# A change to a kernel

A Trainium2 kernel in raw Bass. Each change is traced through the code before it is run; then its result is given, and at the end why.

## The inputs

The reference program's inputs, by name, type and shape:

~~~text
x: float32 [2, 1024, 256]
cond_1024: float32 [2, 256]
L0_cond_w_q: float32 [256, 256]
L0_cond_b_q: float32 [256]
L0_cond_w_k: float32 [256, 256]
L0_cond_b_k: float32 [256]
L0_cond_w_v: float32 [256, 256]
L0_cond_b_v: float32 [256]
L0_cond_w_o: float32 [256, 256]
L0_cond_b_o: float32 [256]
L0_cond_w_f1: float32 [256, 1024]
L0_cond_b_f1: float32 [1024]
L0_cond_w_f2: float32 [1024, 256]
L0_cond_b_f2: float32 [256]
L0_cond_w_ada: float32 [256, 1536]
L0_cond_b_ada: float32 [1536]
~~~

## The kernel

This version passes the check below. Parts that the changes do not touch are left out, as marked.

~~~python
import math
from contextlib import ExitStack
import numpy as np
import concourse.bass as bass
from concourse import mybir
F32 = mybir.dt.float32
F16 = mybir.dt.float16
I32 = mybir.dt.int32
ALU = mybir.AluOpType
ACT = mybir.ActivationFunctionType
AX_X = mybir.AxisListType.X
P = 128
B, S, D, H, FF = 2, 1024, 256, 16, 1024
HD = D // H
KD = D // P
KF = FF // P
TILES = B * S // P
TB = TILES // B
CH = 2
HG = 4
RING = 3
QW = 512
GROUPS = B * (S // QW) * (H // HG)
KT = S // P
KTU = 2
UNITS = GROUPS * KT * KTU
SUMS_LAG = 2
UT = QW // P
LAYER_UNITS = TILES // UT
LAST_ROWS = UT * (LAYER_UNITS - 1)
EPS = 1e-7
EPS2 = EPS * EPS
MAX_TANH = float(np.float32(1.0 - 1e-5))
A = math.atanh(MAX_TANH)
def _beta(a, b):
    return math.exp(math.lgamma(a) + math.lgamma(b) - math.lgamma(a + b))
C = _beta(HD / 2, 0.5) / _beta(D / 2, 0.5)
assert C * C > H and A * A / math.sqrt(HD) < 60
SH1, SC1, G1, SH2, SC2, G2 = range(6)
def _atanh_series():
    w = (0.5 - 0.5 * np.cos(np.pi * (np.arange(2000) + 0.5) / 2000)) * 9 / 49
    fit = np.polynomial.chebyshev.Chebyshev.fit(w, np.arctanh(np.sqrt(w)) / np.sqrt(w), 4)
    return [float(c) for c in fit.convert(kind=np.polynomial.Polynomial).coef]
ATANH = _atanh_series()
def group(g):
    n = H // HG
    return g // (2 * n), g // n % 2, g % n
def key_tile_order():
    first = [(g, kt) for part in (range(0, 4), range(4, 6), range(6, KT)) for g in range(2) for kt in part]
    return first + [(g, kt) for g in range(2, GROUPS) for kt in range(KT)]
ORDER = key_tile_order()
LAST = [ORDER.index((g, KT - 1)) for g in range(GROUPS)]
def timeline():
    fill = {}
    def put(unit, *jobs):
        for job in jobs:
            fill.setdefault(int(unit), []).append(job)
# ... lines 58 to 67 left out
        for kind, later in PROJ_STEPS:
# ... lines 69 to 71 left out
    def layers(v, n, d):
        for kind, each, later in LAYER_STEPS:
            for i, m in enumerate(later):
                put(n + m * d, (kind, each * v + i))
# ... lines 76 to 95 left out
EARLY = (
    (0, ("parts", 3)), (13, ("qkT", 6)), (13, ("qkT", 7)),
    (2, ("x_stats", 1)), (9, ("x_norm", 1)), (22, ("x_rstd", 1)))
PROJ_AT = (22, 46, 76, 100)
PROJ_STEPS = (
    ("u", 0), ("u_sq", 2), ("uT", 2), ("za", 5), ("zv", 5), ("zb", 7), ("split", 7), ("parts", 12))
QKT_STEPS = (21, 23)
LAYERS_AT = (72, 138, 201)
LAYERS_PACE = (1.0, 1.0, 0.9)
LAYER_STEPS = (
# ... lines 106 to 108 left out
    ("ffF", 2, (41, 43)), ("end", 1, (39,)), ("end_y", 1, (43,)), ("end_sq", 4, (49, 50, 51, 52)),
    ("end_norm", 1, (52,)), ("end_tanh", 1, (56,)))
ACC_STEPS = (6, 9)
ON_POOL = 1
TIMELINE = timeline()
SCORES, SUMS = 2, 6
BANKS = {
    "ada": lambda n: {0: SUMS, 5: SUMS + 1}.get(n, SCORES + n - 1),
    "foldT": lambda n: SUMS + n % 2, "foldF": lambda n: SUMS + n, "foldP": lambda n: SUMS, "foldB": lambda n: SUMS,
    "uT": lambda n: 0, "za": lambda n: 1, "zv": lambda n: 0, "zb": lambda n: SUMS + 1 if n < 4 else 1,
    "qT": lambda n: SCORES + 2 * (n % 2) if n < 6 else 0, "kT": lambda n: SCORES + 1 + 2 * (n % 2) if n < 6 else 1,
    "accT": lambda n: n % 2, "oT": lambda n: n % 2, "y": lambda n: n % 2, "u2T": lambda n: n % 2,
    "ffG": lambda n: n % 2, "ffF": lambda n: n % 2,
}
EARLY_TILES = {"u_first": range(0, CH), "u_rest": range(CH, TB)}
TOKEN_STEPS = ("x_rstd", "u_first", "u_rest", "u_sq", "x1_rstd", "mid", "mid_tanh", "u2_norm", "end", "end_norm",
               "end_tanh")
def uses_of_banks():
    at, count = {}, [0] * 8
    for kind, n in TIMELINE:
        for key in ("kT", "qT") if kind == "qkT" else (kind,):
            if key in BANKS:
                bank = BANKS[key](n)
                at[key, n] = (bank, count[bank])
                count[bank] += 1
    return at, count
BANK_USE, BANK_USES = uses_of_banks()
def build(nc, x, cond_t, w_ada, b_ada, w_qkv, b_qkv, w_o, b_o, w_f1, b_f1, b_f1_cols, w_f2, b_f2, out):
    with ExitStack() as ctx:
        def sb(name, shape, dt=F32):
            return ctx.enter_context(nc.sbuf_tensor(name, shape, dt))
        def sem(name):
            return ctx.enter_context(nc.semaphore(name))
        x_sb = sb("x_sb", [P, TILES, D])
        qT = sb("qT", [P, B, H // 2, S], F16)
        kT = sb("kT", [P, B, H // 2, S], F16)
        v1 = sb("v1", [P, TILES, H, HD + 1])
        probs = sb("probs", [P, RING, HG, QW])
        attn0 = sb("attn0", [P, TB, D])
        accT = sb("accT", [P, QW])
        wo_sb = sb("wo_sb", [P, KD, D])
        fg = sb("fg", [P, KD, 2 * D])
        fg_row = sb("fg_row", [P, 2 * D])
        wqkv_sb = sb("wqkv_sb", [P, KD, 3 * D])
        bqkv_sb = sb("bqkv_sb", [P, 3 * D])
        bo_sb = sb("bo_sb", [P, D])
        b2_sb = sb("b2_sb", [P, D])
        mods = sb("mods", [P, B, 6, D])
        identf = sb("identf", [P, P])
        ident = sb("ident", [P, P], F16)
        proj = sb("proj", [P, 4608])
        lay = sb("lay", [P, 2, UT, D])
        small = sb("small", [P, 698])
        u_two = proj[:, 0:512].rearrange("p (t d) -> p t d", t=CH)
        uT = proj[:, 512:1024].rearrange("p (t k m) -> p t k m", t=CH, k=KD)
        z = proj[:, 1024:2560].rearrange("p (t n) -> p t n", t=CH)
        sq = proj[:, 2560:4096].rearrange("p (t n) -> p t n", t=CH)
        q_parts = proj[:, 2560:3584].bitcast(F16).rearrange("p (h s e) -> p h s e", s=4, e=HD)
        k_parts = proj[:, 3584:4608].bitcast(F16).rearrange("p (h s e) -> p h s e", s=4, e=HD)
        q_used = qT[:].bitcast(F32)[:, 0, :, 0:D]
        sq_early = lay[:].rearrange("p i t d -> p (i t d)")[:, 0:CH * 3 * D].rearrange("p (t n) -> p t n", t=CH)
        sqs = [sq_early if c < TB // CH else sq for c in range(TILES // CH)]
        y_sb, x1 = q_used[:, 0:UT], q_used[:, UT:2 * UT]
        u2 = lay[:, 0]
        v_used = v1[:, 0:TB].rearrange("p t h e -> p (t h e)")[:, 0:UT * D]
        tTs = [lay[:, 1].rearrange("p t (k m) -> p t k m", k=KD)] + \
            [v_used.rearrange("p (t k m) -> p t k m", t=UT, k=KD)] * (LAYER_UNITS - 1)
        gz = lay[:, 1]
        pr = probs[:].rearrange("p r h q -> p (r h q)")
        w2w1 = pr[:, 0:4096].rearrange("p (f n) -> p f n", f=KF)
        b1_sb = pr[:, 4096:4096 + FF]
        ada_sb = qT[:, 1].rearrange("p h s -> p (h s)").bitcast(F32)[:, 0:3072].rearrange("p (k n) -> p k n", k=KD)
        k_later = kT[:, 1].rearrange("p h s -> p (h s)").bitcast(F32)
        u_batch = k_later[:, 0:TB * D].rearrange("p (t d) -> p t d", d=D)
        bada_sb = k_later[:, TB * D:TB * D + 6 * D]
        w1_sb = attn0[:].rearrange("p t d -> p (t d)").rearrange("p (k n) -> p k n", k=KD)
        attn1 = kT[:, 0].rearrange("p h s -> p (h s)").bitcast(F32)[:, 0:TB * D].rearrange("p (t d) -> p t d", d=D)
        attn = [attn0[:], attn1]
        dump = mods[:, 0, SH1:SC1 + 1]
        def u_of(c):
            return u_batch[:, CH * c:CH * (c + 1)] if CH * c < TB else u_two
        at = [0]
        def cols(n):
            at[0] += n
            return small[:, at[0] - n:at[0]]
# ... lines 194 to 212 left out
        wk_ps = ctx.enter_context(nc.psum_tensor("wk_ps", [P, 2, 512], F32))
        sc_ps = ctx.enter_context(nc.psum_tensor("sc_ps", [P, 2, 2, QW], F32))
        acc_ps = ctx.enter_context(nc.psum_tensor("acc_ps", [P, 2, QW], F32))
# ... lines 216 to 220 left out
        ld_qkv, ld_bqkv, ld_o, ld_bo = sem("ld_qkv"), sem("ld_bqkv"), sem("ld_o"), sem("ld_bo")
        ld_f1, ld_f2, ld_b1, ld_b1c, ld_b2 = sem("ld_f1"), sem("ld_f2"), sem("ld_b1"), sem("ld_b1c"), sem("ld_b2")
        consts = sem("consts")
        bank_full = [sem(f"bank{i}_full") for i in range(8)]
        bank_free = [sem(f"bank{i}_free") for i in range(8)]
        u_ready = sem("u_ready")
        usq_ready = sem("usq_ready")
        zsq_ready = sem("zsq_ready")
        parts_ready = sem("parts_ready")
        values_ready = sem("values_ready")
        sums_zeroed = sem("sums_zeroed")
        scores_ready = sem("scores_ready")
        probs_ready = sem("probs_ready")
        sums_done = sem("sums_done")
        acc_ready = sem("acc_ready")
        gy_ready = sem("gy_ready")
        y_ready = sem("y_ready")
        ysq_ready = sem("ysq_ready")
        u2_ready, u2sq_ready = sem("u2_ready"), sem("u2sq_ready")
# ... lines 240 to 253 left out
        r1_ready = sem("r1_ready")
        dve_chain, pool_chain, act_chain = sem("dve_chain"), sem("pool_chain"), sem("act_chain")
        block = ctx.enter_context(nc.Block())
        def full(eng, key, n):
            bank, use = BANK_USE[key, n]
            eng.wait_ge(bank_full[bank], use + 1)
            return banks[bank], bank_free[bank]
        def drained(eng, key, n):
            bank, use = BANK_USE[key, n]
            eng.wait_ge(bank_free[bank], use + 1)
        def on_pool(kind, n):
            if kind in ("x_rstd", "u_first", "u_rest", "u_sq"):
                return (kind, n) != ("x_rstd", 0)
            return kind in TOKEN_STEPS and n < ON_POOL
        def token_step(work, kind, n):
            eng, mark, link, ts, mul, add = work.eng, work.mark, work.link, work.ts, work.mul, work.add
            def mobius_norm():
                link(ts(s12, s12, EPS2, ALU.max))
                work.rsqrt(rs12, s12, ts12)
                mark(ts(r_, r_, A, ALU.mult, 1.0, ALU.min))
                link(mul(n_, s2, r_s2))
                mul(tanh_in, n_, r_).then_inc(norm_ready, 1)
            def mobius_factors(x2, tanhs):
                mark(ts(b_, x2, -1.0, ALU.mult, 1.0, ALU.add))
                mark(ts(p_, s3, 2.0, ALU.mult))
                eng.wait_ge(tanh_ready, tanhs)
                link(mul(al, tanh_out, r_s2))
                mark(mul(y2, al, al))
# ... lines 282 to 289 left out
            if kind in ("x_rstd", "x1_rstd"):
                eng.wait_ge(logs_ready, n + 1 if kind == "x_rstd" else B + n + 1)
                st, rstd = ((stats[:, TB * n:TB * (n + 1)], x_rstd[:, TB * n:TB * (n + 1)]) if kind == "x_rstd"
                            else (st1, rstd1))
# ... lines 294 to 302 left out
            elif kind in ("u_first", "u_rest"):
                tiles = slice(EARLY_TILES[kind].start, EARLY_TILES[kind].stop)
                eng.wait_ge(usq_ready, tiles.stop)
                work.clip(ru[:, tiles], usq[:, tiles], clip_t[:, tiles]).then_inc(ru_ready, 1)
            elif kind == "u_sq":
                eng.wait_ge(usq_ready, CH * (n + 1))
                drained(eng, "zb", n - 1)
                work.clip(ru[:, 0:CH], usq[:, 0:CH], clip_t[:, 0:CH]).then_inc(ru_ready, 1)
            elif kind == "mid":
                eng.wait_ge(ysq_ready, UT * (2 * n + 1))
                mobius_norm()
            elif kind == "mid_tanh":
                eng.wait_ge(dots_ready, 3 * n + 1)
                mobius_factors(x_n2[:, UT * n:UT * (n + 1)], 2 * n + 1)
            elif kind == "u2_norm":
                eng.wait_ge(u2sq_ready, UT * (n + 1))
                if n == 0:
                    eng.wait_ge(b1sq_ready, 1)
                link(work.clip(r2, usq2, clip2_t))
                eng.wait_ge(dots_ready, 3 * n + 2)
                mark(mul(d2, d2, r2))
                link(mul(r22, r2, r2))
# ... lines 325 to 331 left out
            elif kind == "end_norm":
                eng.wait_ge(ysq_ready, UT * (2 * n + 2))
                mobius_norm()
            elif kind == "end_tanh":
                eng.wait_ge(dots_ready, 3 * n + 3)
                mobius_factors(n2_1, 2 * n + 2)
        @block.sync
        def _(sp):
            sp.dma_start(x_sb[:, 0:4], x[:, 0:4]).then_inc(ld_x[0], 16)
            sp.dma_start(cond_sb, cond_t).then_inc(ld_cond, 16)
            for i in range(3):
                sp.dma_start(ada_sb[:, :, 512 * i:512 * (i + 1)], w_ada[:, :, 512 * i:512 * (i + 1)]
                             ).then_inc(ld_ada[i], 16)
            sp.dma_start(wqkv_sb[:], w_qkv).then_inc(ld_qkv, 16)
            sp.dma_start(w1_sb, w_f1).then_inc(ld_f1, 16)
            sp.dma_start(w2w1[:, :, 0:D], w_f2).then_inc(ld_f2, 16)
            for i in range(2, 4):
                sp.dma_start(x_sb[:, 4 * i:4 * i + 4], x[:, 4 * i:4 * i + 4]).then_inc(ld_x[i], 16)
            sp.dma_start(wo_sb[:], w_o).then_inc(ld_o, 16)
            for kind, n in TIMELINE:
                if kind == "end_tanh":
                    sp.wait_ge(out_ready, n + 1)
                    sp.dma_start(out[:, UT * n:UT * (n + 1)], u2).then_inc(stored, 16)
            sp.wait_ge(stored, 16 * LAYER_UNITS)
        @block.gpsimd
        def _(pool):
            n = 0
            for t in (identf, ident):
                pool.memset(t[:], 0.0).then_inc(pool_chain, 1)
                n += 1
                pool.wait_ge(pool_chain, n)
                pool.affine_select(out=t[:], in_=t[:], compare_op=ALU.not_equal, fill=1.0, base=0,
                                   pattern=[[-1, P]], channel_multiplier=1).then_inc(consts, 1)
            pool.memset(v1[:, :, :, HD:HD + 1], 1.0).then_inc(consts, 1)
            pool.memset(part_sum, 1.0 / 32).then_inc(consts, 1)
            work = Work(pool, pool_chain, spare=pool_spare)
            work.count = n
            for kind, n in TIMELINE:
                if on_pool(kind, n):
                    token_step(work, kind, n)
                elif kind == "x1_norm":
                    pool.wait_ge(stats_ready, n + 1)
                    if n:
                        pool.wait_ge(stored, 16 * n)
                    less_mean = [work.mark(work.ts(u2[:, t], x1[:, t], st1[:, t, 0:1], ALU.subtract))
                                 for t in range(UT)]
                    for t in range(UT):
                        work.after(less_mean[t])
                        work.mul(u2[:, t], u2[:, t], mods[:, UT * n // TB, SC2]).then_inc(centred_ready, 1)
                elif kind == "parts":
                    pool.wait_ge(heads_ready, n + 1)
                    f = ss[:, 0:CH * 3 * H].rearrange("p (t h) -> p t h", t=CH)
                    values = [work.tt(v1[:, CH * n + t, :, 0:HD],
                                      z[:, t, 2 * D:3 * D].rearrange("p (h e) -> p h e", e=HD),
                                      f[:, t, 2 * H:3 * H].unsqueeze(2).to_broadcast([P, H, HD]), ALU.mult)
                              for t in range(CH)]
                    work.mark(values[0])
                    values[1].then_inc(values_ready, 1)
        @block.scalar
        def _(act):
            act.dma_start(x_sb[:, 4:8], x[:, 4:8]).then_inc(ld_x[1], 16)
            act.dma_start(bada_sb, b_ada.partition_broadcast(P)).then_inc(ld_bada, 16)
            act.dma_start(bqkv_sb[:], b_qkv.partition_broadcast(P)).then_inc(ld_bqkv, 16)
            act.dma_start(b1c_sb, b_f1_cols).then_inc(ld_b1c, 16)
            act.dma_start(b1_sb, b_f1.partition_broadcast(P)).then_inc(ld_b1, 16)
            act.dma_start(bo_sb[:], b_o.partition_broadcast(P)).then_inc(ld_bo, 16)
            act.dma_start(b2_sb[:], b_f2.partition_broadcast(P)).then_inc(ld_b2, 16)
            def square(a, junk, total):
                return act.activation(junk, a, ACT.Square, accum_out=total)
            def copy(o, key, n):
                bank, freed = full(act, key, n)
                if o.dtype == F16:
                    bank = bank.bitcast(F16)
                if len(o.shape) == 3:
                    bank = bank.rearrange("p (h m) -> p h m", m=o.shape[2])
                act.activation(o, bank, ACT.Copy).then_inc(freed, 1)
            tanhs = 0
            for kind, n in TIMELINE:
                if kind in ("u_first", "u_rest"):
                    for t in EARLY_TILES[kind]:
                        act.wait_ge(u_ready, t + 1)
                        square(u_batch[:, t], lay[:, t // UT, t % UT], usq[:, t:t + 1]).then_inc(usq_ready, 1)
                elif kind == "u_sq":
                    act.wait_ge(u_ready, CH * (n + 1))
                    for t in range(CH):
                        square(u_two[:, t], sq[:, 0, D * t:D * (t + 1)], usq[:, t:t + 1]).then_inc(usq_ready, 1)
                elif kind == "uT" and CH * n < TB:
                    copy(uT.rearrange("p t k m -> p (t k m)"), kind, n)
                elif kind == "foldT":
                    copy(w2w1[:, 2 * n:2 * n + 2, D:2 * D], kind, n)
                elif kind == "foldF":
                    copy(fg[:, n], kind, n)
                elif kind == "foldP":
                    copy(b1_parts, kind, n)
                    act.wait_ge(ld_b1, 16)
                    square(b1_sb, b1_sb, b1_n2).then_inc(b1sq_ready, 1)
                elif kind == "foldB":
                    copy(fg_row[:], kind, n)
                elif kind == "split":
                    if n == 0:
                        act.wait_ge(usq_ready, TB)
                    if sqs[n] is sq:
                        full(act, "qT", CH * n - 1)
                    for t in range(CH):
                        drained(act, ("zv", "zb")[t], n)
                        act.activation(sqs[n][:, t], z[:, t], ACT.Square).then_inc(zsq_ready, 1)
                elif kind == "qkT" and n < TB:
                    copy(kT[:, 0, :, P * n:P * (n + 1)], "kT", n)
                    copy(qT[:, 0, :, P * n:P * (n + 1)], "qT", n)
                elif kind == "exp":
                    kt = n // KTU
                    act.wait_ge(scores_ready, n + 1)
                    if n % KTU == 0 and kt >= RING:
                        act.wait_ge(sums_done, kt - RING + 1)
                    act.activation(probs[:, kt % RING, 2 * (n % 2):2 * (n % 2) + 2], sc_ps[:, n % 2],
                                   ACT.Exp, scale=1.0 / math.sqrt(HD)).then_inc(probs_ready, 1)
                elif kind == "mid_sq" and n == LAST_ROWS:
                    v = n // UT
                    for t in range(UT):
                        drained(act, "y", 2 * v + t // 2)
                        square(y_sb[:, t], gz[:, t], s1[:, t:t + 1])
                    act.wait_ge(gy_ready, 2 * v + 1)
# ... lines 454 to 456 left out
                elif kind == "acc":
                    act.wait_ge(sums_done, LAST[n] + 1)
                    if n:
                        full(act, "accT", n - 1)
                    act.activation(accT[:], acc_ps[:, n % 2], ACT.Copy).then_inc(acc_ready, 1)
                elif kind == "x1" and n == LAYER_UNITS - 1:
# ... lines 463 to 483 left out
        def _(pe):
            def take(key, n):
                bank, use = BANK_USE[key, n]
                if use:
                    pe.wait_ge(bank_free[bank], use)
                return banks[bank], bank_full[bank]
            def product(o, lhs, rhs):
                for k in range(KD):
                    mm = pe.matmul(o, lhs(k), rhs(k), start=(k == 0), stop=(k == KD - 1))
                return mm
            def turn(bank, tiles):
                i = 0
                for tile in tiles:
                    for k in range(KD):
                        mm = pe.transpose(bank[:, P * i:P * (i + 1)], tile[:, P * k:P * (k + 1)], identf[:])
                        i += 1
                return mm
            for kind, n in TIMELINE:
                if kind == "ada":
# ... lines 503 to 507 left out
                    product(bank, lambda k: cond_sb[:, k, n // 3:n // 3 + 1].to_broadcast([P, P]),
                            lambda k: ada_sb[:, k, 512 * (n % 3):512 * (n % 3 + 1)]).then_inc(filled, 1)
                elif kind == "foldT":
                    if n == 0:
                        pe.wait_ge(ld_f1, 16)
                    bank, filled = take(kind, n)
                    for f in range(2 * n, 2 * n + 2):
                        for k in range(KD):
                            i = 2 * (f % 2) + k
                            mm = pe.transpose(bank[:, P * i:P * (i + 1)], w1_sb[:, k, P * f:P * (f + 1)], identf[:])
                    mm.then_inc(filled, 1)
                elif kind == "foldF":
                    bank, filled = take(kind, n)
# ... lines 521 to 526 left out
                    if n:
                        drained(pe, "foldF", 0)
                        mm = pe.transpose(bank[:, D:D + P], fg[:, 0, D + P:2 * D], identf[:])
                    mm.then_inc(filled, 1)
                elif kind == "foldP":
                    bank, filled = take(kind, n)
                    pe.wait_ge(ld_b1c, 16)
                    for f in range(KF):
                        j = f % 4
                        mm = pe.matmul(bank[32 * j:32 * (j + 1)], b1c_sb[:, f:f + 1].to_broadcast([P, 32]), w2w1[:, f],
                                       start=(f < 4), stop=(f >= 4), tile_position=(0, 32 * j))
                    mm.then_inc(filled, 1)
                elif kind == "foldB":
                    drained(pe, "foldP", n)
                    bank, filled = take(kind, n)
                    pe.matmul(bank, part_sum.to_broadcast([P, P]), b1_parts, start=True, stop=True
                              ).then_inc(filled, 1)
                elif kind == "uT":
                    bank, filled = take(kind, n)
                    pe.wait_ge(u_ready, CH * (n + 1))
                    if n == 0:
                        pe.wait_ge(consts, 4)
                    turn(bank, [u_of(n)[:, t] for t in range(CH)]).then_inc(filled, 1)
                elif kind == "za":
                    if n == 0:
                        pe.wait_ge(ld_qkv, 16)
                    drained(pe, "uT", n)
                    bank, filled = take("za", n)
                    product(bank, lambda k: uT[:, 0, k], lambda k: wqkv_sb[:, k, 0:2 * D]).then_inc(filled, 1)
                elif kind == "zv":
                    bank, filled = take("zv", n)
                    for t in range(CH):
                        mm = product(bank[:, D * t:D * (t + 1)], lambda k: uT[:, t, k],
                                     lambda k: wqkv_sb[:, k, 2 * D:3 * D])
                    mm.then_inc(filled, 1)
                elif kind == "zb":
                    bank, filled = take("zb", n)
                    product(bank, lambda k: uT[:, 1, k], lambda k: wqkv_sb[:, k, 0:2 * D]).then_inc(filled, 1)
                elif kind == "qkT":
                    pe.wait_ge(parts_ready, n // CH + 1)
                    for parts, key in ((k_parts, "kT"), (q_parts, "qT")):
                        bank, filled = take(key, n)
                        for h in range(H // 2):
                            h0 = H * (n % CH) + 2 * h
                            mm = pe.transpose(bank.bitcast(F16)[:, P * h:P * (h + 1)],
                                              parts[:, h0:h0 + 2].rearrange("p h s e -> p (h s e)"), ident[:])
                        mm.then_inc(filled, 1)
                elif kind == "exp":
                    g, kt = ORDER[n // KTU]
                    b, qh, hg = group(g)
                    if n == 0:
                        for i in range(SCORES, SUMS):
                            pe.wait_ge(bank_free[i], BANK_USES[i])
                    if n % KTU == 0 and hg == 0:
                        if qh == 0:
                            drained(pe, "kT", TB * b + kt)
                        if kt == 0:
                            for t in range(UT):
                                drained(pe, "qT", TB * b + UT * qh + t)
                    if n >= 2:
                        pe.wait_ge(probs_ready, n - 1)
                    for j in range(2):
                        rows = slice(64 * j, 64 * (j + 1))
                        mm = pe.matmul(sc_ps[:, n % 2, j], kT[rows, b, 2 * hg + n % 2, P * kt:P * (kt + 1)],
                                       qT[rows, b, 2 * hg + n % 2, QW * qh:QW * (qh + 1)], start=True, stop=True,
                                       tile_position=(64 * j, 0))
                    mm.then_inc(scores_ready, 1)
                elif kind == "sums":
                    g, kt = ORDER[n]
                    b, _, hg = group(g)
                    pe.wait_ge(probs_ready, KTU * (n + 1))
                    if n == 0:
                        pe.wait_ge(sums_zeroed, 1)
                    if kt == 0 and g >= 2:
                        pe.wait_ge(acc_ready, g - 1)
                    if g in (0, GROUPS // 2) and kt % CH == 0:
                        pe.wait_ge(values_ready, (TB * b + kt) // CH + 1)
                    for j in range(HG):
                        mm = pe.matmul(acc_ps[32 * j:32 * j + HD + 1, g % 2], v1[:, TB * b + kt, HG * hg + j],
                                       probs[:, n % RING, j], start=(kt == 0), stop=(kt == KT - 1),
                                       tile_position=(0, 32 * j))
                    mm.then_inc(sums_done, 1)
                elif kind == "accT":
                    bank, filled = take(kind, n)
                    pe.wait_ge(acc_ready, n + 1)
                    for t in range(UT):
                        mm = pe.transpose(bank[:, P * t:P * (t + 1)], accT[:, P * t:P * (t + 1)], identf[:])
                    mm.then_inc(filled, 1)
                elif kind == "oT":
                    drained(pe, "accT", (H // HG) * (n // 2 + 1) - 1)
                    bank, filled = take(kind, n)
                    turn(bank, [attn[2 * n // TB][:, (2 * n + t) % TB] for t in range(2)]).then_inc(filled, 1)
                elif kind == "y":
                    if n == 0:
# ... lines 621 to 623 left out
                    for t in range(2):
                        mm = product(bank[:, D * t:D * (t + 1)], lambda k: tTs[n // 2][:, 2 * (n % 2) + t, k],
                                     lambda k: wo_sb[:, k])
                    mm.then_inc(filled, 1)
                elif kind == "u2T":
                    pe.wait_ge(u2_ready, n // 2 + 1)
                    bank, filled = take(kind, n)
                    turn(bank, [u2[:, 2 * (n % 2) + t] for t in range(2)]).then_inc(filled, 1)
                elif kind in ("ffG", "ffF"):
                    if n == 0:
# ... lines 634 to 637 left out
                    for t in range(2):
                        mm = product(bank[:, D * t:D * (t + 1)], lambda k: tTs[n // 2][:, 2 * (n % 2) + t, k],
                                     lambda k: fg[:, k, part])
                    mm.then_inc(filled, 1)
        @block.vector
        def _(dve):
            work = Work(dve, dve_chain)
            mark, after, link, tt, ts, stt = work.mark, work.after, work.link, work.tt, work.ts, work.stt
            def square(a, junk, total):
                return dve.tensor_tensor_reduce(junk, a, a, 1.0, 0.0, ALU.mult, ALU.add, total)
            def dots(a, b, o, uses):
                if uses > 1:
                    dve.wait_ge(dots_ready, uses - 1)
                done = []
                for t in range(UT):
                    if t >= 2:
                        after(done[t - 2])
                    ins = dve.tensor_tensor_reduce(dump[:, t % 2], a(t), b(t), 1.0, 0.0, ALU.mult, ALU.add,
                                                   o[:, t:t + 1])
                    if t < UT - 1:
                        done.append(mark(ins))
                ins.then_inc(dots_ready, 1)
# ... lines 660 to 677 left out
            def row_norm(st, n2, w):
                t1, t2, n, s = (t[:, 0:w] for t in rowt[0:4])
                mean, var = st[:, :, 0], st[:, :, 1]
                link(tt(t1, mean, mean, ALU.mult))
                link(tt(t1, t1, var, ALU.add))
                mark(ts(n2, t1, float(D), ALU.mult))
                link(ts(t1, t1, float(D), ALU.mult, EPS2, ALU.max))
                work.rsqrt(t2, t1, n)
                link(tt(n, t1, t2, ALU.mult))
                link(ts(n, n, MAX_TANH, ALU.min))
                atanh(s, n, w).then_inc(logs_ready, 1)
            def row_stats(st, raw, done):
                for t, ready in enumerate(raw):
                    after(ready)
                    ins = dve.bn_aggr(st[:, t], bn[:, t])
                    if t < len(raw) - 1:
                        mark(ins)
                ins.then_inc(done, 1)
            def x_stats(b):
                raw = []
                for t in range(TB):
                    if t % 4 == 0:
                        dve.wait_ge(ld_x[2 * b + t // 4], 16)
                    raw.append(mark(dve.bn_stats(bn[:, t], x_sb[:, TB * b + t])))
                row_stats(stats[:, TB * b:TB * (b + 1)], raw, x_stats_ready)
                dve.wait_ge(x_stats_ready, b + 1)
            def modulate(o, rows, st, rstd, scale, shift, w, done):
                first = []
                for t in range(w + 1):
                    if t < w:
                        first.append(mark(stt(o(t), rows(t), st(t), scale, ALU.subtract, ALU.mult)))
                    if t:
                        after(first[t - 1])
                        stt(o(t - 1), o(t - 1), rstd(t - 1), shift, ALU.mult, ALU.add).then_inc(done, 1)
            def mobius_ab(uses):
                dve.wait_ge(ab_ready, uses)
                link(dve.reciprocal(t_, t_))
                tt(a_, a_, t_, ALU.mult).then_inc(a_ready, 1)
                link(tt(b_, b_, t_, ALU.mult))
# ... lines 717 to 722 left out
            for kind, n in TIMELINE:
                if kind in TOKEN_STEPS and not on_pool(kind, n) and kind != "end_tanh":
                    token_step(work, kind, n)
                if kind == "ada_add":
                    bank, freed = full(dve, "ada", n)
                    tt(mods[:, n // 3, 2 * (n % 3):2 * (n % 3) + 2].rearrange("p m d -> p (m d)"), bank,
                       bada_sb[:, 512 * (n % 3):512 * (n % 3 + 1)], ALU.add).then_inc(freed, 1)
                elif kind == "x_stats":
                    x_stats(n)
# ... lines 732 to 744 left out
                elif kind == "uT" and CH * n >= TB:
                    bank, freed = full(dve, kind, n)
                    dve.tensor_copy(uT.rearrange("p t k m -> p (t k m)"), bank).then_inc(freed, 1)
                elif kind in ("za", "zv", "zb"):
                    if n == 0:
# ... lines 750 to 752 left out
                    if kind == "za":
                        if n:
                            dve.wait_ge(values_ready, n)
                        dve.wait_ge(ru_ready, 1 if n == 0 else max(2, n - TB // CH + 3))
                        stt(z[:, 0, 0:2 * D], bank, ru[:, t0:t0 + 1], bqkv_sb[:, 0:2 * D],
                            ALU.mult, ALU.add).then_inc(freed, 1)
                    elif kind == "zv":
                        mark(stt(z[:, 0, 2 * D:], bank[:, 0:D], ru[:, t0:t0 + 1], bqkv_sb[:, 2 * D:],
                                 ALU.mult, ALU.add))
                        stt(z[:, 1, 2 * D:], bank[:, D:2 * D], ru[:, t0 + 1:t0 + 2], bqkv_sb[:, 2 * D:],
                            ALU.mult, ALU.add).then_inc(freed, 1)
                    else:
                        stt(z[:, 1, 0:2 * D], bank, ru[:, t0 + 1:t0 + 2], bqkv_sb[:, 0:2 * D],
                            ALU.mult, ALU.add).then_inc(freed, 1)
                elif kind == "split":
                    if n:
                        dve.wait_ge(values_ready, n)
                    nh = CH * 3 * H
                    for t in range(CH):
                        dve.wait_ge(zsq_ready, CH * n + t + 1)
                        link(dve.tensor_reduce(ss[:, 3 * H * t:3 * H * (t + 1)],
                                               sqs[n][:, t].rearrange("p (h e) -> p h e", e=HD), AX_X, ALU.add))
                    link(dve.tensor_reduce(ss[:, nh:], ss[:, 0:nh].rearrange("p (s h) -> p s h", h=H), AX_X, ALU.add))
                    link(ts(ss, ss, EPS2, ALU.max))
                    work.rsqrt(rn, ss, split_t)
                    link(ts(rn[:, nh:], rn[:, nh:], C * A, ALU.mult, C, ALU.min))
                    stt(ss[:, 0:nh].rearrange("p (s h) -> p s h", h=H),
                        rn[:, 0:nh].rearrange("p (s h) -> p s h", h=H), A,
                        rn[:, nh:].unsqueeze(2).to_broadcast([P, CH * 3, H]), ALU.mult, ALU.min
                        ).then_inc(heads_ready, 1)
                elif kind == "parts":
                    dve.wait_ge(heads_ready, n + 1)
                    if n:
                        full(dve, "qT", CH * n - 1)
                    f = ss[:, 0:CH * 3 * H].rearrange("p (t h) -> p t h", t=CH)
                    qk = [mark(tt(z[:, t, 0:2 * D].rearrange("p (h e) -> p h e", e=HD),
                                  z[:, t, 0:2 * D].rearrange("p (h e) -> p h e", e=HD),
                                  f[:, t, 0:2 * H].unsqueeze(2).to_broadcast([P, 2 * H, HD]), ALU.mult))
                          for t in range(CH)]
                    his = []
                    for t in range(CH):
                        after(qk[t])
                        for s, parts in ((0, q_parts), (1, k_parts)):
                            his.append(mark(dve.tensor_copy(
                                parts[:, H * t:H * (t + 1), 0],
                                z[:, t, D * s:D * (s + 1)].rearrange("p (h e) -> p h e", e=HD))))
                    los = []
                    for t in range(CH):
                        for s, parts, lo in ((0, q_parts, 2), (1, k_parts, 1)):
                            after(his[2 * t + s])
                            los.append(mark(tt(parts[:, H * t:H * (t + 1), lo],
                                               z[:, t, D * s:D * (s + 1)].rearrange("p (h e) -> p h e", e=HD),
                                               parts[:, H * t:H * (t + 1), 0], ALU.subtract)))
                    mark(dve.tensor_copy(q_parts[:, :, 1], q_parts[:, :, 0]))
                    after(los[-1])
                    mark(dve.tensor_copy(q_parts[:, :, 3], q_parts[:, :, 2]))
                    dve.tensor_copy(k_parts[:, :, 2:4], k_parts[:, :, 0:2]).then_inc(parts_ready, 1)
                elif kind == "qkT" and n >= TB:
                    for key, dst in (("kT", kT), ("qT", qT)):
                        bank, freed = full(dve, key, n)
                        dve.tensor_copy(dst[:, 1, :, P * (n - TB):P * (n - TB + 1)],
                                        bank.bitcast(F16).rearrange("p (h m) -> p h m", m=P)).then_inc(freed, 1)
                elif kind == "sums_zero":
                    for i in range(SUMS, 8):
                        dve.wait_ge(bank_free[i], BANK_USES[i])
                    dve.memset(acc_ps[:], 0.0).then_inc(sums_zeroed, 1)
                elif kind == "accT":
                    b, qh, hg = group(n)
                    bank, freed = full(dve, kind, n)
                    rows = bank.rearrange("p (t h e) -> p t h e", h=HG, e=32)
                    if n:
                        drained(dve, "accT", n - 1)
                    link(dve.reciprocal(rden, rows[:, :, :, HD]))
                    o = attn[b][:, UT * qh:UT * (qh + 1), HG * HD * hg:HG * HD * (hg + 1)]
                    tt(o.rearrange("p t (h e) -> p t h e", e=HD), rows[:, :, :, 0:HD],
                       rden.unsqueeze(3).to_broadcast([P, UT, HG, HD]), ALU.mult).then_inc(freed, 1)
                elif kind in ("oT", "u2T"):
                    bank, freed = full(dve, kind, n)
                    dve.tensor_copy(tTs[n // 2][:, 2 * (n % 2):2 * (n % 2) + 2].rearrange("p t k m -> p (t k m)"), bank
                                    ).then_inc(freed, 1)
                elif kind == "y":
                    if n == 0:
# ... lines 835 to 838 left out
                    mark(stt(y_sb[:, 2 * (n % 2)], bank[:, 0:D], 1.0 / C, bo_sb[:], ALU.mult, ALU.add))
                    stt(y_sb[:, 2 * (n % 2) + 1], bank[:, D:], 1.0 / C, bo_sb[:], ALU.mult, ALU.add).then_inc(freed, 1)
                elif kind == "gy":
                    drained(dve, "y", 2 * n + 1)
# ... lines 843 to 846 left out
                elif kind in ("mid_sq", "end_sq") and n < LAST_ROWS:
                    t, squares = n % UT, 2 * UT * (n // UT) + n % UT + (UT if kind == "end_sq" else 0)
                    if t == 0:
                        dve.wait_ge(dots_ready, 3 * (n // UT) + (3 if kind == "end_sq" else 1))
                    else:
                        dve.wait_ge(ysq_ready, squares)
                        after(first_square)
                    first_square = mark(square(y_sb[:, t], dump[:, 0], s1[:, t:t + 1]))
                    square((gz if kind == "end_sq" else x1)[:, t], dump[:, 1], s2[:, t:t + 1]).then_inc(ysq_ready, 1)
                elif kind == "u2_sq" and n < LAST_ROWS:
                    t = n % UT
# ... lines 858 to 892 left out
                elif kind == "ffG":
                    bank, freed = full(dve, kind, n)
                    for i in range(2):
# ... lines 896 to 903 left out
                        if i:
                            ins.then_inc(freed, 1)
                            drained(dve, kind, n)
                        else:
                            first_ug = mark(ins)
                elif kind == "ffF" and n // 2 < LAYER_UNITS - 1:
                    bank, freed = full(dve, kind, n)
                    dve.wait_ge(u2sq_ready, UT * (n // 2 + 1))
                    dve.tensor_copy(y_sb[:, 2 * (n % 2):2 * (n % 2) + 2], bank.rearrange("p (t d) -> p t d", t=2)
                                    ).then_inc(freed, 1)
                elif kind == "end_y":
                    b = UT * n // TB
# ... lines 916 to 953 left out
class Work:
    def __init__(self, eng, chain, spare=None):
        self.eng, self.chain, self.spare, self.count = eng, chain, spare, 0
    def mark(self, ins):
        self.count += 1
        ins.then_inc(self.chain, 1)
        return self.count
    def after(self, n):
        self.eng.wait_ge(self.chain, n)
    def link(self, ins):
        self.after(self.mark(ins))
    def tt(self, o, a, b, op):
        return self.eng.tensor_tensor(o, a, b, op)
    def ts(self, o, a, s1, op1, s2=None, op2=None):
        if op2 is None:
            return self.eng.tensor_scalar(o, a, s1, None, op1)
        return self.eng.tensor_scalar(o, a, s1, s2, op1, op2)
    def stt(self, o, a, s, b, op1, op2):
        return self.eng.scalar_tensor_tensor(o, a, s, b, op1, op2)
    def mul(self, o, a, b):
        return self.tt(o, a, b, ALU.mult)
    def add(self, o, a, b):
        return self.tt(o, a, b, ALU.add)
# ... lines 977 to 1000 left out
    def clip(self, r, n2, t):
        self.link(self.ts(n2, n2, EPS2, ALU.max))
        self.rsqrt(r, n2, t)
        return self.ts(r, r, A, ALU.mult, 1.0, ALU.min)
def kernel(x, cond_1024, L0_cond_w_q, L0_cond_b_q, L0_cond_w_k, L0_cond_b_k, L0_cond_w_v, L0_cond_b_v,
# ... lines 1006 to 1009 left out
    def rows(w):
        w = np.asarray(w)
        return np.ascontiguousarray(w.reshape(-1, P, w.shape[-1]).transpose(1, 0, 2))
# ... lines 1013 to 1026 left out
    ap = {k: nc.dram_tensor(k, a.shape, mybir.dt.from_np(a.dtype), kind="ExternalInput").ap()
          for k, a in arrays.items()}
    out = nc.dram_tensor("out_x", (P, TILES, D), F32, kind="ExternalOutput").ap()
# ... lines 1030 to 1035 left out
~~~

## The check

Each version is built for the chip and then run in the instruction-level simulator with its race detector on. The run must end, and the outputs must be finite and agree with the reference within bounds. A version can fail by a data race, a semaphore race, a deadlock, NaN or inf, wrong values, a read of memory that it has not written, or a refusal by the build. The simulator fills memory that was never written with NaN and refuses most reads of bytes that still belong to an earlier tile.

## Change 1, to the kernel above

~~~diff
--- before.py
+++ after.py
@@ -116,7 +116,6 @@
     "ada": lambda n: {0: SUMS, 5: SUMS + 1}.get(n, SCORES + n - 1),
     "foldT": lambda n: SUMS + n % 2, "foldF": lambda n: SUMS + n, "foldP": lambda n: SUMS, "foldB": lambda n: SUMS,
     "uT": lambda n: 0, "za": lambda n: 1, "zv": lambda n: 0, "zb": lambda n: SUMS + 1 if n < 4 else 1,
-    "qT": lambda n: SCORES + 2 * (n % 2) if n < 6 else 0, "kT": lambda n: SCORES + 1 + 2 * (n % 2) if n < 6 else 1,
     "accT": lambda n: n % 2, "oT": lambda n: n % 2, "y": lambda n: n % 2, "u2T": lambda n: n % 2,
     "ffG": lambda n: n % 2, "ffF": lambda n: n % 2,
 }
@@ -126,11 +125,10 @@
 def uses_of_banks():
     at, count = {}, [0] * 8
     for kind, n in TIMELINE:
-        for key in ("kT", "qT") if kind == "qkT" else (kind,):
-            if key in BANKS:
-                bank = BANKS[key](n)
-                at[key, n] = (bank, count[bank])
-                count[bank] += 1
+        if kind in BANKS:
+            bank = BANKS[kind](n)
+            at[kind, n] = (bank, count[bank])
+            count[bank] += 1
     return at, count
 BANK_USE, BANK_USES = uses_of_banks()
 def build(nc, x, cond_t, w_ada, b_ada, w_qkv, b_qkv, w_o, b_o, w_f1, b_f1, b_f1_cols, w_f2, b_f2, out):
@@ -155,7 +153,6 @@
         b2_sb = sb("b2_sb", [P, D])
         mods = sb("mods", [P, B, 6, D])
         identf = sb("identf", [P, P])
-        ident = sb("ident", [P, P], F16)
         proj = sb("proj", [P, 4608])
         lay = sb("lay", [P, 2, UT, D])
         small = sb("small", [P, 698])
@@ -163,6 +160,8 @@
         uT = proj[:, 512:1024].rearrange("p (t k m) -> p t k m", t=CH, k=KD)
         z = proj[:, 1024:2560].rearrange("p (t n) -> p t n", t=CH)
         sq = proj[:, 2560:4096].rearrange("p (t n) -> p t n", t=CH)
+        q_rows = proj[:, 2560:3584].bitcast(F16).rearrange("p (t n) -> p t n", t=CH)
+        k_rows = proj[:, 3584:4608].bitcast(F16).rearrange("p (t n) -> p t n", t=CH)
         q_parts = proj[:, 2560:3584].bitcast(F16).rearrange("p (h s e) -> p h s e", s=4, e=HD)
         k_parts = proj[:, 3584:4608].bitcast(F16).rearrange("p (h s e) -> p h s e", s=4, e=HD)
         q_used = qT[:].bitcast(F32)[:, 0, :, 0:D]
@@ -227,6 +226,8 @@
         usq_ready = sem("usq_ready")
         zsq_ready = sem("zsq_ready")
         parts_ready = sem("parts_ready")
+        kT_ready = [sem(f"kT{t}_ready") for t in range(TILES)]
+        qT_ready = [sem(f"qT{t}_ready") for t in range(TILES)]
         values_ready = sem("values_ready")
         sums_zeroed = sem("sums_zeroed")
         scores_ready = sem("scores_ready")
@@ -261,6 +262,10 @@
         def drained(eng, key, n):
             bank, use = BANK_USE[key, n]
             eng.wait_ge(bank_free[bank], use + 1)
+        def turned(eng, n):
+            for t in range(CH * n, CH * (n + 1)):
+                eng.wait_ge(kT_ready[t], 16)
+                eng.wait_ge(qT_ready[t], 16)
         def on_pool(kind, n):
             if kind in ("x_rstd", "u_first", "u_rest", "u_sq"):
                 return (kind, n) != ("x_rstd", 0)
@@ -349,19 +354,23 @@
                 sp.dma_start(x_sb[:, 4 * i:4 * i + 4], x[:, 4 * i:4 * i + 4]).then_inc(ld_x[i], 16)
             sp.dma_start(wo_sb[:], w_o).then_inc(ld_o, 16)
             for kind, n in TIMELINE:
-                if kind == "end_tanh":
+                if kind == "qkT":
+                    sp.wait_ge(parts_ready, n // CH + 1)
+                    b, cols_ = n // TB, slice(P * (n % TB), P * (n % TB + 1))
+                    sp.dma_start_transpose(kT[:, b, :, cols_], k_rows[:, n % CH]).then_inc(kT_ready[n], 16)
+                    sp.dma_start_transpose(qT[:, b, :, cols_], q_rows[:, n % CH]).then_inc(qT_ready[n], 16)
+                elif kind == "end_tanh":
                     sp.wait_ge(out_ready, n + 1)
                     sp.dma_start(out[:, UT * n:UT * (n + 1)], u2).then_inc(stored, 16)
             sp.wait_ge(stored, 16 * LAYER_UNITS)
         @block.gpsimd
         def _(pool):
             n = 0
-            for t in (identf, ident):
-                pool.memset(t[:], 0.0).then_inc(pool_chain, 1)
-                n += 1
-                pool.wait_ge(pool_chain, n)
-                pool.affine_select(out=t[:], in_=t[:], compare_op=ALU.not_equal, fill=1.0, base=0,
-                                   pattern=[[-1, P]], channel_multiplier=1).then_inc(consts, 1)
+            pool.memset(identf[:], 0.0).then_inc(pool_chain, 1)
+            n += 1
+            pool.wait_ge(pool_chain, n)
+            pool.affine_select(out=identf[:], in_=identf[:], compare_op=ALU.not_equal, fill=1.0, base=0,
+                               pattern=[[-1, P]], channel_multiplier=1).then_inc(consts, 1)
             pool.memset(v1[:, :, :, HD:HD + 1], 1.0).then_inc(consts, 1)
             pool.memset(part_sum, 1.0 / 32).then_inc(consts, 1)
             work = Work(pool, pool_chain, spare=pool_spare)
@@ -400,8 +409,6 @@
                 return act.activation(junk, a, ACT.Square, accum_out=total)
             def copy(o, key, n):
                 bank, freed = full(act, key, n)
-                if o.dtype == F16:
-                    bank = bank.bitcast(F16)
                 if len(o.shape) == 3:
                     bank = bank.rearrange("p (h m) -> p h m", m=o.shape[2])
                 act.activation(o, bank, ACT.Copy).then_inc(freed, 1)
@@ -431,13 +438,10 @@
                     if n == 0:
                         act.wait_ge(usq_ready, TB)
                     if sqs[n] is sq:
-                        full(act, "qT", CH * n - 1)
+                        turned(act, n - 1)
                     for t in range(CH):
                         drained(act, ("zv", "zb")[t], n)
                         act.activation(sqs[n][:, t], z[:, t], ACT.Square).then_inc(zsq_ready, 1)
-                elif kind == "qkT" and n < TB:
-                    copy(kT[:, 0, :, P * n:P * (n + 1)], "kT", n)
-                    copy(qT[:, 0, :, P * n:P * (n + 1)], "qT", n)
                 elif kind == "exp":
                     kt = n // KTU
                     act.wait_ge(scores_ready, n + 1)
@@ -545,7 +549,7 @@
                     bank, filled = take(kind, n)
                     pe.wait_ge(u_ready, CH * (n + 1))
                     if n == 0:
-                        pe.wait_ge(consts, 4)
+                        pe.wait_ge(consts, 3)
                     turn(bank, [u_of(n)[:, t] for t in range(CH)]).then_inc(filled, 1)
                 elif kind == "za":
                     if n == 0:
@@ -562,15 +566,6 @@
                 elif kind == "zb":
                     bank, filled = take("zb", n)
                     product(bank, lambda k: uT[:, 1, k], lambda k: wqkv_sb[:, k, 0:2 * D]).then_inc(filled, 1)
-                elif kind == "qkT":
-                    pe.wait_ge(parts_ready, n // CH + 1)
-                    for parts, key in ((k_parts, "kT"), (q_parts, "qT")):
-                        bank, filled = take(key, n)
-                        for h in range(H // 2):
-                            h0 = H * (n % CH) + 2 * h
-                            mm = pe.transpose(bank.bitcast(F16)[:, P * h:P * (h + 1)],
-                                              parts[:, h0:h0 + 2].rearrange("p h s e -> p (h s e)"), ident[:])
-                        mm.then_inc(filled, 1)
                 elif kind == "exp":
                     g, kt = ORDER[n // KTU]
                     b, qh, hg = group(g)
@@ -579,10 +574,10 @@
                             pe.wait_ge(bank_free[i], BANK_USES[i])
                     if n % KTU == 0 and hg == 0:
                         if qh == 0:
-                            drained(pe, "kT", TB * b + kt)
+                            pe.wait_ge(kT_ready[TB * b + kt], 16)
                         if kt == 0:
                             for t in range(UT):
-                                drained(pe, "qT", TB * b + UT * qh + t)
+                                pe.wait_ge(qT_ready[TB * b + UT * qh + t], 16)
                     if n >= 2:
                         pe.wait_ge(probs_ready, n - 1)
                     for j in range(2):
@@ -783,7 +778,7 @@
                 elif kind == "parts":
                     dve.wait_ge(heads_ready, n + 1)
                     if n:
-                        full(dve, "qT", CH * n - 1)
+                        turned(dve, n - 1)
                     f = ss[:, 0:CH * 3 * H].rearrange("p (t h) -> p t h", t=CH)
                     qk = [mark(tt(z[:, t, 0:2 * D].rearrange("p (h e) -> p h e", e=HD),
                                   z[:, t, 0:2 * D].rearrange("p (h e) -> p h e", e=HD),
@@ -807,11 +802,6 @@
                     after(los[-1])
                     mark(dve.tensor_copy(q_parts[:, :, 3], q_parts[:, :, 2]))
                     dve.tensor_copy(k_parts[:, :, 2:4], k_parts[:, :, 0:2]).then_inc(parts_ready, 1)
-                elif kind == "qkT" and n >= TB:
-                    for key, dst in (("kT", kT), ("qT", qT)):
-                        bank, freed = full(dve, key, n)
-                        dve.tensor_copy(dst[:, 1, :, P * (n - TB):P * (n - TB + 1)],
-                                        bank.bitcast(F16).rearrange("p (h m) -> p h m", m=P)).then_inc(freed, 1)
                 elif kind == "sums_zero":
                     for i in range(SUMS, 8):
                         dve.wait_ge(bank_free[i], BANK_USES[i])
~~~

### Trace

1. Hunks in order.
- `BANKS` loses `"qT"` and `"kT"`; `uses_of_banks` counts by `kind` alone, touching banks 0 to 5.
- `ident` is dropped; `q_rows` and `k_rows` are new views of `proj[:, 2560:4608]`.
- 32 semaphores `kT_ready[t]`, `qT_ready[t]` and a helper `turned` are added.
- SP issues two `dma_start_transpose` per `qkT`.
- Pool builds `identf` only; `consts` tops out at 3 and `pool_chain` starts at 1.
- ACT loses its `qkT` copies and the F16 bitcast; its `split` waits `turned`.
- PE loses the `qkT` transposes; `consts` and the score waits change.
- DVE `parts` waits `turned`; its `qkT` copies go.

2. Layout of the views. The range 3584:4608 is 1024 fp32, or 2048 fp16. `k_rows` splits it into t=2 rows of 1024. `k_parts` is h=32, s=4, e=16, so heads 16t to 16t+15 cover elements 1024t to 1024t+1023. The removed PE code took `h0 = H * (n % CH) + 2 * h`, two heads, 128 elements, at 1024(n%2)+128h. The view starts there and runs through h=0..7. The old result was kT[p, b, h, 128(n%8)+m] = source[m, 128h+p]. The new destination `kT[:, b, :, cols_]` is [128, 8, 128], also 128 KiB elements in all (128×1024). With the usual blocking of a 1024-wide transpose into 8 blocks of 128 partitions, the values land identically. The Trainium skill does not say how the builder maps a three-dimensional destination; no printed line contradicts this mapping.

3. Is the operand legal for a DMA transpose? The Trainium skill's page "DMA: Bandwidth & Descriptors" asks for HWDGE, an SBUF destination, a 2-byte dtype, partitions in multiples of 16 and 32-byte alignment. SP issues it; both sides are F16; 128 partitions; each destination run starts at a multiple of 256 bytes and blocks step 2048 bytes; the sources start at byte 10240 or 14336 plus 2048t inside `proj`. No accumulate or cast is involved. An SBUF source is not excluded there.

4. Can two transposes corrupt each other? The same page warns about two descriptor streams transposing at once. Only `sp.dma_start_transpose` transposes by DMA among the printed lines; ACT's issues are plain loads. All transposes are one SP stream, and ordinary loads beside a transpose need nothing. There is no collective or remote write.

5. Source written before it is read? SP waits `parts_ready >= n // CH + 1`: n=0 waits 1, n=7 waits 4, n=15 waits 8. DVE increments on the last instruction, `k_parts[:, :, 2:4]`. Earlier writes: `los` are marked, and `after(los[-1])` covers them all; the copy into `q_parts[:, :, 1]` precedes that and the copy into slot 3 follows it. These two are marked without a later wait before the increment. The old PE consumer used the same increment to read `q_parts`, so the question is whether a DMA differs: SP starts only after a later DVE instruction has completed. The page on VectorE says ScalarE-, VectorE- and GpSimd-style queues start the next op after the pipe empties, so the last copy's completion follows both. Closed.

6. Source overwritten too early? DVE `parts` n calls `turned(dve, n - 1)`: tiles 2n-2 and 2n-1, both keys, 16 each. For n=4 these are tiles 6 and 7. ACT writes `sq` (2560:4096) from n=4 on, and waits `turned(act, n - 1)` before it. For n<4 it writes `sq_early` in `lay`, away from the parts. Full 16 on a semaphore used by one DMA means all data landed.

7. Destination aliases. `ada_sb` is qT[:,1]; `u_batch` and `bada_sb` are kT[:,1]. The first DMA into batch 1 is n=8, behind `parts_ready >= 5`. Could it beat readers that the later DVE copy used to follow? `u_batch`: PE `uT` 0 to 3 fill a bank that ACT copies; PE `za` waits that, DVE reads `za`, then reaches `parts` 3. ACT's squares increment `usq_ready`, then `ru_ready`, waited by DVE `za`. `ada_sb`: PE fills the bank, DVE `ada_add` waits it. `bada_sb`: PE waits `bank_free` of banks 2 to 5 at `exp` 0, and later PE work (`uT` 4 at unit 22+) feeds DVE before `parts` 4; `ada` 0 and 5 sit in banks 6 and 7, whose reuse and `sums_zero` wait the count. The body of `timeline` is left out, so the exact place of `ada_add` is not claimed beyond these waits.

8. Destination read by PE. At hg==0, qh==0, that is g=0 and g=8, each kt waits `kT_ready[8b+kt]`. At kt==0, hg==0, that is g=0, 4, 8, 12, four `qT_ready` entries: 0..3, 4..7, 8..11, 12..15. Groups 1 to 3 come after g=0's same kt in `ORDER` (parts 0..3, 4..5, 6..7), so PE has waited already. `attn1` over kT[:,0] and `y_sb` over qT[:,0] are written only after scores that followed these waits.

9. Deadlock? SP walks `TIMELINE`. Tiles 6 and 7 are at unit 13 after `parts` 3 at unit 0. `PROJ_AT` 22 gives `parts` 4 at 34, needing 6 and 7; tiles 8 and 9 at 43 and 45; `parts` 5 at 58; the last, tiles 14 and 15, at 121 and 123 after `parts` 7 at 112. g=8 begins at unit 128. PE's first late key tile, (0,6), is order index 12, unit 24. The `end_tanh` stores follow far later. SP's opening loads are issued without waits, so no cycle appears.

10. Banks. With kT and qT gone, banks 2 to 5 hold one `ada` use each, so `exp` 0 waits `bank_free[i] >= 1`, met by `ada_add`. Banks 0 and 1 lose their n>=6 uses, and `take`, `full`, `drained` all read the recomputed table. Removed waits on PE were `parts_ready` and bank frees; the uses after them still take their own. No printed `full` or `drained` names the dropped keys.

11. Constants. Pool now increments `consts` on the select and two memsets: 3, as PE waits. `pool_chain` is 1 when `work.count = n` sets 1. No printed line uses `ident`. ACT `copy` now serves F32 outputs only (`uT`, `foldT`, `foldF`, `foldP`, `foldB`).

12. Lost ACT ordering: could `sq_early` of split n+1 overwrite rows DVE still reduces? ACT waits `drained` of `zv` n+1, a DVE instruction after split n's linked reductions. Closed.

13. Budget: the change frees 256 bytes per partition and adds 32 semaphores.

14. Weighing. No fault was found in order, space or counts. The riskiest new access is the transpose write into kT[:,1] and qT[:,1] over `u_batch` and `ada_sb`, closed by `sp.wait_ge(parts_ready, n // CH + 1)`. The residual doubts are the builder's treatment of an SBUF-to-SBUF transpose with eight blocks and left-out lines. The forecast is a pass.

Verdict before the run: it passes the check (chance of passing: 77 in 100).

### Result

The version failed with a data race.

~~~text
RaceCondition: Single-core race (core 0)
WRITE(proj) without proper synchronization with prior op READ(proj) that updates qT6_ready to 16, but this WRITE only waited on qT6_ready >= 0. The prior op is SDMA packets on HWDGE queue of SP (qSPDynamicHW) engines 0,1,2,3,4,5,6,7,8,9,10,11,12,13,14,15 (#24 on engine 0).
Prior Instruction I-83 :  SP DmaTransposeAnt out=[dt.float16@qT_set+768:[[16384, 128], [1024, 8], [1, 128]]] in=[dt.float16@proj_set+5120:[[9216, 128], [1, 1024]]] tile_src_rows=16 tile_src_cols=128  update:S[qT6_ready]+=16
Current Instruction I-723 : ACT Activation wait:S[u_ready]>=10 out=[dt.float32@proj_set+2560:[[4608, 128], [1, 256]], dt.float32@small_set+208:[[698, 128], [1, 1]]] in=[dt.float32@proj_set:[[4608, 128], [1, 256]], 0, 1, 0] func=ActivationFunctionType.Square  update:S[usq_ready]++1
~~~

## Trying a fix

The message sets ACT's Square, waiting `u_ready` >= 10, against SP's transpose of tile 6. 10 is `CH * (n + 1)` at n=4, so this is `u_sq` 4, whose junk output `sq[:, 0, D * t:D * (t + 1)]` starts at `proj` 2560. The transpose reads fp16 element 5120, the same bytes: `q_rows` row 0. Before the change, ACT's own `qkT` copies had waited for PE's reads of tiles 6 and 7; later, DVE's copies of tiles 8 and 9 (unit 45) preceded `u` 5 (46). Removing both copies lost that order. Step 6 looked at `split`, whose `turned` comes after `u_sq`. ACT has to wait for both tiles of pair n-1 before its first square, in every `u_sq`. Placed there, the wait leaves DVE's modulation free. No other printed write to the parts lacks it.

~~~diff
--- before.py
+++ after.py
@@ -421,4 +421,5 @@
                 elif kind == "u_sq":
                     act.wait_ge(u_ready, CH * (n + 1))
+                    turned(act, n - 1)
                     for t in range(CH):
                         square(u_two[:, t], sq[:, 0, D * t:D * (t + 1)], usq[:, t:t + 1]).then_inc(usq_ready, 1)
~~~

`turned(act, n - 1)` waits for the full 16 of tiles 6 and 7 at n=4, up to 12 and 13 at n=7, so each junk write follows the reads. Those transposes sit earlier in `TIMELINE` (units 13 and 45 against 24 and 48), so no cycle is seen. No count or space changes. What remains is a second lost order in left-out lines, or a block mapping of the transpose that gives wrong values; a pass is likelier. Chance of passing: 77 in 100.

The patched version passed the check.

The pass confirms the lost order at `u_sq`; the patched version was not run on a chip. It cures the fault but adds needless order: "ACT has to wait for both tiles" is false. Both squares together write `proj` 2560:3072, only the even tile's `q_rows[:, 0]`, so that tile's `qT_ready` would do; ACT gives up overlap with the odd tile's two transposes. `split`'s own `turned` is now redundant. The unit numbers assume the left-out body of `timeline`.

## Why change 1 failed

The deciding rule is from the Trainium skill's page "DMA: Bandwidth & Descriptors": a DMA's semaphore shows its data movement to be finished only at the full count, here 16. A compute engine's write over its source has to be ordered after the DMA's completion, which that count shows. In the kernel before the change, ACT's `full` wait inside `copy` gave the same proof for PE's reads. On a chip nothing holds the square back either, so a late tile-6 transpose could turn squares into q, if the timing allows it (not run).

The trace in hindsight. Step 6 went wrong: "ACT writes `sq` (2560:4096) from n=4 on, and waits `turned(act, n - 1)` before it." It took `split` for the only writer of `sq`. `PROJ_STEPS` puts `u_sq` at 2 and `split` at 7. Listing the waits lost with ACT's deleted copies would have shown it; step 10 listed only PE's, and step 12 asked only about `sq_early`.

Step 5 closed on a false rule. The VectorE page speaks of the Vector engine's own pipe, and it says that the DRAIN there is not a data-visibility fence. The patched version, which keeps those printed copies, passed; that settles nothing about the chip.

Step 2's "128 KiB elements" should be 131072 elements. Step 9's "far later" is too strong: if the left-out call passes `LAYERS_AT` as the start, 72 plus 56 puts the first `end_tanh` at unit 128, only five after tile 15's 123; the order it relied on still holds.

To carry over. When a copy is replaced by a DMA, list the waits that the removed copy gave its own engine and, through that engine's semaphores, the others. Then check that every later compute-engine write to the DMA's source bytes, including junk outputs through aliased views, is ordered after that DMA's completion, for example by its own wait on the full count or through another engine that waited.
